# Row pitch of the two fp16 operand tables widened, with the views cut from them and a scratch tile re-placed

A Trainium2 kernel in raw Bass, reviewed for correctness before it was run.

## The reference

~~~python
import numpy as np
import jax
import jax.numpy as jnp
def _softmax(x, axis=-1):
    return jax.nn.softmax(x, axis=axis)
def _gelu(x):
    return jax.nn.gelu(x, approximate=True)
def _silu(x):
    return jax.nn.silu(x)
def _sigmoid(x):
    return jax.nn.sigmoid(x)
def _layernorm(x, axis=-1, eps=1e-05):
    m = jnp.mean(x, axis=axis, keepdims=True)
    v = jnp.var(x, axis=axis, keepdims=True)
    return (x - m) / jnp.sqrt(v + eps)
def _scatter_add(tgt, idx, src, axis=0):
    return tgt.at[idx].add(src)
def _segment_sum(src, seg, n):
    return jax.ops.segment_sum(src, seg, n)
kernel_name = 'mk_adj_resnorm_d2_adj_r2_572d19'
def setup_inputs(seed: int=0):
    np.random.seed(seed)
    _w = jnp.asarray
    def _rec_inputs():
        import jax
        import jax.numpy as jnp
        _gk = jax.random.key(seed)
        x = -0.0002928 + 1 * jax.random.normal(jax.random.fold_in(_gk, 1), (8192, 128), jnp.float32)
        _a = jax.random.bernoulli(jax.random.fold_in(_gk, 2), 0.00195312, (8192, 8192))
        _a = jnp.logical_or(_a, jnp.swapaxes(_a, -1, -2))
        _a = jnp.logical_or(_a, jnp.eye(8192, dtype=bool))
        adj = _a.astype(jnp.int32)
        return (x, adj)
    x, adj = _rec_inputs()
    def _L0_gnn_setup():
        import jax, jax.numpy as jnp
        import numpy as np
        N = 8192
        F_IN = 128
        F_OUT = 128
        key = jax.random.key(seed)
        k1, k2, k3 = jax.random.split(key, 3)
        x = jax.random.normal(k1, (N, F_IN), dtype=jnp.float32)
        adj = jax.random.randint(k2, (N, N), 0, 2, dtype=jnp.int32)
        stdv = np.sqrt(6.0 / (2 * F_IN + F_OUT)).astype(np.float32)
        weight = jax.random.uniform(k3, (2 * F_IN, F_OUT), dtype=jnp.float32, minval=-stdv, maxval=stdv)
        bias = jnp.zeros((F_OUT,), dtype=jnp.float32)
        return {'x': x, 'adj': adj, 'weight': weight, 'bias': bias}
    _L0_gnn_all = _L0_gnn_setup()
    _L0_gnn_in = {k: v for k, v in _L0_gnn_all.items() if k in ('weight', 'bias')}
    del _L0_gnn_all
    def _L1_gnn_setup():
        import jax, jax.numpy as jnp
        import numpy as np
        N, IN_DIM, OUT_DIM = (4096, 128, 128)
        key = jax.random.key(seed)
        k1, k2, k3, k4 = jax.random.split(key, 4)
        x = jax.random.normal(k1, (N, IN_DIM), dtype=jnp.float32)
        adj = jax.random.randint(k2, (N, N), 0, 2, dtype=jnp.int32)
        W = jax.random.normal(k3, (OUT_DIM, IN_DIM), dtype=jnp.float32) / np.sqrt(IN_DIM)
        a = jax.random.normal(k4, (2 * OUT_DIM,), dtype=jnp.float32) / np.sqrt(2 * OUT_DIM)
        return {'x': x, 'adj': adj, 'W': W, 'a': a}
    _L1_gnn_all = _L1_gnn_setup()
    _L1_gnn_in = {k: v for k, v in _L1_gnn_all.items() if k in ('W', 'a')}
    del _L1_gnn_all
    return {'x': x, 'adj': adj, 'L0_gnn_weight': _L0_gnn_in['weight'], 'L0_gnn_bias': _L0_gnn_in['bias'], 'L1_gnn_W': _L1_gnn_in['W'], 'L1_gnn_a': _L1_gnn_in['a']}
def reference(x, adj, L0_gnn_weight, L0_gnn_bias, L1_gnn_W, L1_gnn_a):
    import jax
    import jax.numpy as jnp
    def _L0_gnn_ref(x, adj, weight, bias):
        import jax, jax.numpy as jnp
        import numpy as np
        N = 8192
        F_IN = 128
        F_OUT = 128
        a = adj.astype(x.dtype)
        deg = jnp.sum(a, axis=1, keepdims=True)
        x1 = a @ x / deg
        n_x = jnp.concatenate([x1, x], axis=1)
        return n_x @ weight + bias
    def _L1_gnn_ref(x, adj, W, a):
        import jax, jax.numpy as jnp
        import numpy as np
        N, IN_DIM, OUT_DIM = (4096, 128, 128)
        h = jnp.einsum('ni,oi->no', x, W)
        out_dim = W.shape[0]
        a1, a2 = (a[:out_dim], a[out_dim:])
        e_i = h @ a1
        e_j = h @ a2
        e = e_i[:, None] + e_j[None, :]
        e = jnp.where(adj == 0, -jnp.inf, e)
        attn_weights = jax.nn.softmax(e, axis=1)
        h_new = attn_weights @ h
        return h_new
    x = _layernorm(x + _L0_gnn_ref(x, adj, L0_gnn_weight, L0_gnn_bias), axis=-1)
    x = _layernorm(x + _L1_gnn_ref(x, adj, L1_gnn_W, L1_gnn_a), axis=-1)
    return x
_drawn_inputs = setup_inputs
def setup_inputs(seed=0):
    import zlib
    import numpy as np
    out = dict(_drawn_inputs(seed))
    spreads = {'L0_gnn_bias': (0.0, 0.1)}
    factors = {}
    for name, (base, spread) in spreads.items():
        noise = np.random.default_rng([zlib.crc32(name.encode()), seed]).standard_normal(out[name].shape)
        drawn = base * np.exp(spread * noise) if base else spread * noise
        out[name] = jnp.asarray(drawn.astype(out[name].dtype))
    for name, factor in factors.items():
        out[name] = (out[name] * factor).astype(out[name].dtype)
    return out
~~~

## The kernel before

This version passed the check below.

Parts that the change does not touch are left out, as marked.

~~~python
import itertools
import math
from contextlib import ExitStack
import concourse.bass as bass
from concourse import mybir
def bass_two_graph_layers(
    nc: bass.Bass,
    x: bass.AP,
    adj: bass.AP,
    w0: bass.AP,
    b0: bass.AP,
    w1: bass.AP,
    a1: bass.AP,
    out: bass.AP,
):
    fp32, fp16, fp8 = mybir.dt.float32, mybir.dt.float16, mybir.dt.float8e4
    i32, u32 = mybir.dt.int32, mybir.dt.uint32
    ALU, ACT, AX = mybir.AluOpType, mybir.ActivationFunctionType, mybir.AxisListType
    N, F = x.shape
    P = 128
    QUAD = 32
    NQ = P // QUAD
    BYTES = 4
    JQ = N // NQ
    NB = JQ // (QUAD * BYTES)
    NBLK = NB * BYTES
    TILES = N // P
    GROUP = 4
    GROUPS = TILES // GROUP
    TW = NB * P
    SLOTS = 6
    CHECKS = 2
    QUARTERS = 4
    QBLK = NBLK // QUARTERS
    HCOLS = F + 1
    XCOLS = 2 * F + 2
    LO = F + 1
    COUNT = F
    FIRST_INLINE = 3
    EARLY = FIRST_INLINE * GROUP
    CATCH = 12
    CAUGHT = [2, 3, 3]
    CTILES = GROUP * len(CAUGHT)
    CWORDS = P * max(CAUGHT)
    def bands_of(g):
        return g - 1 if g >= FIRST_INLINE else 0
    def done_of(g):
        return bands_of(g) if g >= FIRST_INLINE else CAUGHT[g]
    XSCALE = 4096.0
    X_MAX, X_MIN = 15.0, 2.0 ** -14
    W_SHIFT = 8.0 * math.log(2.0)
    E_ABOVE = 3.0 * math.log(2.0)
    W_CAP = W_SHIFT + E_ABOVE + 0.01
    E_BELOW = 7.0
    W_NORM2 = 7.0
    EPS = 1e-5
    EDGE = [128.0, 128.0, 192.0, 144.0]
    KEPT_BIT = [4, 6, 2, 0]
    KEPT = [1 << bit for bit in KEPT_BIT]
    FOREIGN = 0x8A
    UNPACKED_BIT, UNPACKED = 4, 2.0 ** -5
    BIT_SCALE = [UNPACKED / edge for edge in EDGE]
    PAIRS = GROUPS // 2 - 1
    def every_byte(b):
        return b * 0x01010101
    turns = [(GROUP * 0 + c) for c in range(GROUP)]
    for g in range(1, GROUPS // 2):
        for c in range(GROUP):
            turns += [GROUP * g + c, GROUP * (GROUPS - g) + c]
    turns += [GROUP * (GROUPS // 2) + c for c in range(GROUP)]
    loads = []
    for t in turns:
        if t // GROUP not in loads:
            loads.append(t // GROUP)
    turn_of = {t: u for u, t in enumerate(turns)}
    VERDICT = 8
    order_of = {g: j for j, g in enumerate(loads)}
    def last_turn(j):
        return turn_of[GROUP * loads[j] + GROUP - 1]
    def store_of(g):
        return g // 2 if g < 2 * PAIRS else g - PAIRS
    def stored_bit(g, c):
        return KEPT_BIT[c] + (g % 2 if g < 2 * PAIRS else 0)
    STORES = store_of(GROUPS - 1) + 1
    KEEP_UNTIL = {1: 8, 0: 12}
    store_order = [2, 3, 1, 4, 5, 0, 6, 7, 8]
    stored_at = {n: place for place, n in enumerate(store_order)}
    packed_dram = nc.dram_tensor("packed_adj", (STORES, P, TW), u32, kind="Internal").ap()
    part_dram = nc.dram_tensor("partial_sums", (GROUPS, P, GROUP * HCOLS), fp32, kind="Internal").ap()
    h_dram = nc.dram_tensor("g_h_rows", (N, HCOLS), fp32, kind="Internal").ap()
    x1_dram = nc.dram_tensor("g_x1_rows", (N, F), fp32, kind="Internal").ap()
    e_dram = nc.dram_tensor("g_e_row", (TILES, P), fp32, kind="Internal").ap()
    adj_chunks = adj.rearrange("i (a j) -> (i a) j", a=NQ)
    x_quarters = x.rearrange("(a s b w c) f -> s a w b (c f)", a=NQ, s=QUARTERS, b=NB // QUARTERS, w=QUAD, c=BYTES)
    out_groups = out.rearrange("(a g w c) f -> g a w c f", a=NQ, w=QUAD, c=BYTES)
    adj_tiles = adj.rearrange("(t p) j -> t p j", p=P)
    x_tiles = x.rearrange("(t p) f -> t p f", p=P)
    h_tiles = h_dram.rearrange("(t p) f -> t p f", p=P)
    x1_tiles = x1_dram.rearrange("(t p) f -> t p f", p=P)
    e_tiles = e_dram.rearrange("t (p o) -> t p o", o=1)
    e_row = e_dram.rearrange("(o t) p -> o (t p)", o=1)
    out_tiles = out.rearrange("(t p) f -> t p f", p=P)
    ctx = ExitStack()
    with ctx:
        def sb(name, shape, dt):
            return ctx.enter_context(nc.sbuf_tensor(name, shape, dt))
        def ps(name):
            return ctx.enter_context(nc.psum_tensor(name, [P, 512], fp32))
        def sem(name):
            return ctx.enter_context(nc.semaphore(name))
        adj_in = sb("adj_in", [P, SLOTS, JQ], i32)
        edges = sb("edges", [P, 2, 2, JQ], fp8)
        edgesT = sb("edgesT", [P, 2, TW], u32)
        packed = sb("packed", [P, 2, TW], u32)
        parts0 = sb("parts0", [P, NBLK, XCOLS], fp16)
        parts1 = sb("parts1", [P, NBLK, XCOLS], fp16)
        x_all = sb("x_all", [P, NBLK, F], fp32)
        partial = sb("partial", [P, 2, GROUP, HCOLS], fp32)
        h_row = sb("h_row", [P, 2, GROUP, HCOLS], fp32)
        stray = sb("stray", [P, TW // CHECKS], u32)
        agg_lo = sb("agg_lo", [P, HCOLS], fp32)
        agg = sb("agg", [P, F], fp32)
        part_lo = sb("part_lo", [P, HCOLS], fp32)
        zsum = part_lo
        z = sb("z", [P, 2, F], fp32)
        xT_late = sb("xT_late", [P, GROUP, P], fp32)
        catT = xT_late[:, 0:2, :].rearrange("p c i -> p (c i)")
        x1T = sb("x1T", [P, P], fp32)
        stats = sb("stats", [P, 2, 6], fp32)
        mean_var = sb("mean_var", [P, 2, 2], fp32)
        std = sb("std", [P, 2], fp32)
        rstd = sb("rstd", [P, 2], fp32)
        eps = sb("eps", [P, 1], fp32)
        rcount = sb("rcount", [P, 1], fp32)
        e_all = sb("e_all", [P, TILES], fp32)
        w0_sb = sb("w0_sb", [P, 2, F], fp32)
        w0_self = sb("w0_self", [P, F], fp32)
        w1_sb = sb("w1_sb", [P, F], fp32)
        w1T = sb("w1T", [P, HCOLS], fp32)
        a2_sb = sb("a2_sb", [P, 1], fp32)
        bias = sb("bias", [P, F], fp32)
        ident = sb("ident", [P, P], fp32)
        ones = sb("ones", [1, P], fp32)
        chunk = sb("chunk", [P, 1], u32)
        x_big = sb("x_big", [P, NBLK], fp32)
        gate = sb("gate", [P, 8], fp32)
        okay = sb("okay", [P, 4], fp32)
        top = sb("top", [1, 4], fp32)
        verdict = sb("verdict", [1, 4], fp32)
        flag = sb("flag", [1, 1], i32)
        shift = sb("shift", [P, 1], fp32)
        top_row = sb("top_row", [P, 1], fp32)
        adj_flat = adj_in[:, :, :].rearrange("p s j -> p (s j)")
        packed_in = adj_flat[:, 0:4 * TW].bitcast(u32).rearrange("p (s w) -> p s w", s=4)
        part_in = adj_flat[:, 4 * TW:4 * TW + 5 * GROUP * HCOLS].bitcast(fp32).rearrange("p (s n) -> p s n", s=5)
        y_out = edges[:, :, :, :].rearrange("p h r j -> p (h r j)").bitcast(fp32)\
            .rearrange("p (s c f) -> p s c f", s=4, c=GROUP)
        words_of_turn = [edgesT[:, 0, :], edgesT[:, 1, :], packed[:, 1, :], packed[:, 0, :]]
        def late_blocks(first, last):
            return parts1[:, first:last, :].rearrange("p n f -> p (n f)").bitcast(u32)
        words_of_pair = [late_blocks(48, 64)[:, 0:TW], late_blocks(32, 48)[:, 0:TW]] + [packed[:, 1, :]] * (PAIRS - 2)
        CBLOCK = 20
        late = late_blocks(CBLOCK, 32)
        sizes = [2 * CWORDS, GROUP * HCOLS, HCOLS]
        ends = list(itertools.accumulate(sizes))
        c_words = late[:, 0:ends[0]].rearrange("p (k w) -> p k w", k=2)
        c_part = late[:, ends[0]:ends[1]].bitcast(fp32).rearrange("p (c f) -> p c f", c=GROUP)
        c_lo = late[:, ends[1]:ends[2]].bitcast(fp32)
        g_adj = adj_flat[:, 0:N]
        g_rows = x_all[:, :, :].rearrange("p n f -> p (n f)")
        g_mat = parts1[:, :, :].rearrange("p n f -> p (n f)").bitcast(fp32).rearrange("p (n f) -> p n f", f=HCOLS)
        g_e = parts0[:, :, :].rearrange("p n f -> p (n f)").bitcast(fp32)[:, 0:N]
        g_blockT = edgesT[:, 0, 0:8 * P].bitcast(fp32).rearrange("p (s i) -> p s i", s=2)
        g_x = xT_late[:, 2, :]
        g_x1_row = xT_late[:, 3, :]
        g_h_row = h_row[:, 0, 0, :]
        g_y = y_out[:, 0, 0, :]
        ps_agg = [ps("ps_agg0"), ps("ps_agg1")]
        ps_part = ps("ps_part")
        ps_catT = ps("ps_catT")
        ps_y = ps("ps_y")
        ps_x1T = ps("ps_x1T")
        ps_h = ps("ps_h")
        ps_small = ps("ps_small")
        sums = [ps_agg[0], ps_agg[1], ps_part, ps_y]
        ps_caught = ps_small
        xT = partial[:, :, :, :].rearrange("p s c f -> p (s c f)")[:, 0:2 * GROUP * P]\
            .rearrange("p (s c i) -> p s c i", s=2, c=GROUP)
        ps_xT = [ps_catT, ps_x1T]
        ps_u = [ps_y, ps_h]
        ps_v = [ps_part, ps_agg[1]]
        ps_xT_late, ps_v_late = ps_catT, ps_y
        g_banks = [ps_agg[1], ps_small]
        s_xfirst = sem("x_first_words_landed")
        s_x = [sem(f"x_landed{s}") for s in range(QUARTERS)]
        s_xp = [sem(f"x_lower_landed{s}") for s in range(QUARTERS)]
        s_const = sem("w0_landed")
        s_bias = sem("bias_landed")
        s_const1 = sem("w1_and_a_landed")
        s_fill = sem("constants_filled")
        s_id = sem("ident_cleared")
        s_w1T = sem("w1T_done")
        s_w1Tc = sem("w1T_copied")
        s_hi0 = sem("u_hi_made")
        s_lo0 = sem("u_lo_made")
        s_xbig = sem("u_extremes_made")
        s_norm = sem("w_norm_made")
        s_adj = [sem(f"adj_landed{s}") for s in range(SLOTS)]
        s_chunk = sem("chunk_numbers_made")
        s_conv = sem("quarter_converted")
        s_tr = sem("quarter_transposed")
        s_check = sem("checked")
        s_pack = sem("tile_packed")
        s_joined = sem("pair_joined")
        s_pkst = sem("packed_stored")
        s_agg = sem("agg_summed")
        s_rdeg = sem("rdegree_made")
        s_aglo = sem("agg_lo_scaled")
        s_part = sem("partial_summed")
        s_partlo = sem("partial_lo_scaled")
        s_partk = sem("partial_made")
        s_partst = sem("partial_stored")
        s_self = sem("w0_self_made")
        s_xT = sem("xT_done")
        s_xTc = [sem("even_xT_copied"), sem("odd_xT_copied")]
        s_u = sem("u_done")
        s_v = sem("v_done")
        s_vkept = sem("v_kept")
        s_xTl = sem("late_xT_done")
        s_xTlc = sem("late_xT_copied")
        s_z = sem("z_made")
        s_bn = sem("bn_made")
        s_stats = sem("stats_made")
        s_std = sem("std_made")
        s_rstd = sem("rstd_made")
        s_x1 = sem("x1_made")
        s_x1T = sem("x1T_done")
        s_x1Tc = sem("x1T_copied")
        s_h = sem("h_done")
        s_hc = sem("h_copied")
        s_max0 = sem("max_made")
        s_max0T = sem("max_transposed")
        s_top0 = sem("band0_max_made")
        s_neg = sem("shift_made")
        s_bc = sem("shift_broadcast")
        s_shift = sem("shift_copied")
        s_e = sem("e_kept")
        s_exponent = sem("exponents_made")
        s_w = sem("weights_made")
        s_wh = sem("weighted_made")
        s_hi1 = sem("weighted_hi_made")
        s_lo1 = sem("weighted_lo_made")
        s_gate = sem("gates_made")
        s_redT = sem("gates_transposed")
        s_top = sem("extremes_made")
        s_vord = sem("verdict_steps")
        s_flag = sem("flag_made")
        s_cunp = sem("caught_words_unpacked")
        s_csum = sem("caught_summed")
        s_clo = sem("caught_lo_copied")
        s_ckept = sem("caught_kept")
        s_cst = sem("caught_stored")
        s_pkld = [sem(f"packed_landed{s}") for s in range(5)]
        s_partld = [sem(f"partial_landed{s}") for s in range(5)]
        s_unp = sem("unpacked")
        s_sum1 = sem("sum1_done")
        s_padd = sem("partial_added")
        s_sum1r = sem("sum1_read")
        s_rden = sem("rdenominator_made")
        s_z1 = sem("z1_made")
        s_bn1 = sem("bn1_made")
        s_st1 = sem("stats1_made")
        s_std1 = sem("std1_made")
        s_rstd1 = sem("rstd1_made")
        s_out = sem("out_made")
        s_outst = [sem(f"out_stored{s}") for s in range(4)]
# ... lines 277 to 317 left out
        FIRST_AFTER = [4, 6, 8, 10, 12, 14]
        WARM = [6, 8]
        AHEAD = 2
        def late_group(t):
            return t + 1 if AHEAD <= t + 1 < GROUPS else None
        def contract(eng, bank, words, moving, blocks, first, last):
            rows = words.bitcast(fp8).rearrange("p (b i c) -> p b c i", i=P, c=BYTES)
            cols = moving.shape[2]
            for n in blocks:
                done = eng.matmul(bank[:, 0:cols], rows[:, n // BYTES, n % BYTES, :], moving[:, n, :],
                                  start=(n == first), stop=(n == last))
            return done
        def general_loop(eng, step):
# ... lines 331 to 345 left out
        ALL_STORED = [16 * NQ * sum(1 for j in range(GROUPS - 1) if j % 4 == s) for s in range(4)]
# ... lines 347 to 349 left out
        def load_x(eng, s, a, landed):
            first = 1 if s == 0 else 0
            eng.dma_start(x_all[QUAD * a:QUAD * (a + 1), QBLK * s + BYTES * first:QBLK * (s + 1), :]
                          .rearrange("p (b c) f -> p b (c f)", c=BYTES), x_quarters[s, a][:, first:, :])\
                .then_inc(landed, 16)
        def store_last_rows(eng, a):
# ... lines 356 to 359 left out
        def _(sp):
# ... lines 361 to 444 left out
            with sp.Else():
                def step(layer, t):
                    g_before(sp, layer, t)
                    if isinstance(t, int) and layer == 0:
                        sp.wait_ge(s_sum1, TILES)
                        sp.dma_start(g_mat[:, :, 0:F], x.rearrange("(n p) f -> p n f", p=P)).then_inc(g_matl, 16)
                    if isinstance(t, int) and layer == 1:
                        sp.wait_ge(g_hst, 48 * TILES)
                        sp.dma_start(g_mat[:, :, 0:F], h_dram[:, 0:F].rearrange("(n p) f -> p n f", p=P))\
                            .then_inc(g_matl, 16)
                        sp.dma_start(g_e, e_row.to_broadcast([P, N])).then_inc(g_matl, 16)
# ... lines 456 to 459 left out
        def _(act):
# ... lines 461 to 495 left out
            def copy_h(t):
                act.wait_ge(s_h, t + 1)
                wait(act, s_lo1, t // GROUP - 1)
                act.activation(h_row[:, t // GROUP % 2, t % GROUP, :], ps_h[:, 0:HCOLS], ACT.Copy).then_inc(s_hc, 1)
            def deviation(t):
                act.wait_ge(s_stats, t + 1)
# ... lines 502 to 507 left out
            def weighted_hi(g):
# ... lines 509 to 511 left out
                for n in KEEP_UNTIL:
                    if g == KEEP_UNTIL[n]:
                        act.wait_ge(s_pkst, 16 * (stored_at[n] + 1))
                act.activation(parts1[:, GROUP * g:GROUP * (g + 1), 0:HCOLS], h_row[:, g % 2, :, :], ACT.Copy)\
                    .then_inc(s_hi1, 1)
            for j in range(GROUPS + 1):
# ... lines 518 to 555 left out
            store_last_rows(act, 3)
            act.wait_ge(s_flag, 1)
            general = act.value_load(flag[0:1, 0:1], min_val=0, max_val=1)
            with act.If(general == 0):
                pass
            with act.Else():
                def step(layer, t):
                    u = TILES * layer + t
                    if layer == 1:
                        act.wait_ge(g_masked, t + 1)
                        act.activation(g_rows, g_rows, ACT.Exp, bias=shift[:, :]).then_inc(g_exp, 1)
                    for c in range(NBLK // 4):
                        act.wait_ge(g_T, NBLK // 4 * u + c + 1)
                        wait(act, g_used, NBLK // 4 * u + c - 1)
                        act.activation(g_blockT[:, c % 2, :], g_banks[c % 2][:, :], ACT.Copy).then_inc(g_Tc, 1)
                    if layer == 0:
                        act.wait_ge(g_catT, t + 1)
                        act.activation(catT[:, :], ps_catT[:, 0:2 * P], ACT.Copy).then_inc(g_catTc, 1)
                    act.wait_ge(g_stats, u + 1)
                    act.activation(std[:, 0:1], mean_var[:, 0, 1:2], ACT.Sqrt, bias=eps[:, :]).then_inc(g_std, 1)
                    if layer == 0:
                        act.wait_ge(g_x1T, t + 1)
                        act.activation(x1T[:, :], ps_x1T[:, 0:P], ACT.Copy).then_inc(g_x1Tc, 1)
                        act.wait_ge(g_h, t + 1)
                        wait(act, g_hst, 48 * t)
                        act.activation(g_h_row, ps_h[:, 0:HCOLS], ACT.Copy).then_inc(g_hc, 1)
                general_loop(act, step)
        @block.tensor
        def _(pe):
            def transpose_x(j):
                if j == 0:
                    pe.wait_ge(s_xfirst, 16 * NQ)
                elif j < QUARTERS:
                    pe.wait_ge(s_x[0], 16 * NQ)
                else:
                    pe.wait_ge(s_x[j // QUARTERS], 16 * 2)
                    pe.wait_ge(s_xp[j // QUARTERS], 16 * 2)
                wait(pe, s_xTc[j % 2], j // 2)
                for c in range(GROUP):
                    last = pe.transpose(ps_xT[j % 2][:, c * P:(c + 1) * P], x_all[:, GROUP * j + c, :], ident[:, :])
                last.then_inc(s_xT, 1)
            def dense(j):
                pe.wait_ge(s_xTc[j % 2], j // 2 + 1)
                wait(pe, s_lo0, j - 1)
                for c in range(GROUP):
                    last = pe.matmul(ps_u[j % 2][:, c * F:(c + 1) * F], xT[:, j % 2, c, :], w0_sb[:, 0, :],
                                     start=True, stop=True)
                last.then_inc(s_u, 1)
            def dense_self(j):
                if j == 0:
                    pe.wait_ge(s_self, 1)
                for c in range(GROUP):
                    last = pe.matmul(ps_v[j][:, c * F:(c + 1) * F], xT[:, j, c, :], w0_self[:, :],
                                     start=True, stop=True)
                last.then_inc(s_v, 1)
            def late_transpose_x(j):
                wait(pe, s_xTlc, j - AHEAD)
                for c in range(GROUP):
                    last = pe.transpose(ps_xT_late[:, c * P:(c + 1) * P], x_all[:, GROUP * j + c, :], ident[:, :])
                last.then_inc(s_xTl, 1)
            def late_dense_self(j):
                pe.wait_ge(s_xTlc, j - AHEAD + 1)
                pe.wait_ge(s_vkept, j)
                for c in range(GROUP):
                    last = pe.matmul(ps_v_late[:, c * F:(c + 1) * F], xT_late[:, c, :], w0_self[:, :],
                                     start=True, stop=True)
                last.then_inc(s_v, 1)
            pe.wait_ge(s_fill, 1)
            for j in range(GROUPS + 1):
                for _ in range(WARM[j] if j < len(WARM) else 0):
                    pe.transpose(ps_small[:, 0:P], ident[:, :], ident[:, :])
                if j < GROUPS:
                    transpose_x(j)
                if j == 1:
                    pe.wait_ge(s_const, 16)
                if j > 0:
                    dense(j - 1)
                if 0 < j <= AHEAD:
                    dense_self(j - 1)
            pe.wait_ge(s_const1, 16 * 2)
            pe.transpose(ps_small[:, 0:P], w1_sb[:, :], ident[:, :])
            pe.matmul(ps_small[:, F:F + 1], w1_sb[:, :], a2_sb[:, :], start=True, stop=True).then_inc(s_w1T, 1)
            def first_layer(t):
                pe.wait_ge(s_tr, NQ * (t + 1))
                wait(pe, s_z, t - 1)
                if t == 0:
                    pe.wait_ge(s_lo0, GROUPS)
                if t == 1:
                    pe.wait_ge(s_vkept, AHEAD)
                contract(pe, ps_agg[t % 2], edgesT[:, t % 2, :], parts0[:, :, 0:2 * F + 1],
                         range(NBLK), 0, NBLK - 1).then_inc(s_agg, 1)
            def transpose_x1(t):
                pe.wait_ge(s_x1, t + 1)
                wait(pe, s_x1Tc, t)
                pe.transpose(ps_x1T[:, 0:P], x_all[:, t, :], ident[:, :]).then_inc(s_x1T, 1)
            def hidden(t):
                if t == 0:
                    pe.wait_ge(s_w1Tc, 1)
                pe.wait_ge(s_x1Tc, t + 1)
                wait(pe, s_hc, t)
                pe.matmul(ps_h[:, 0:HCOLS], x1T[:, :], w1T[:, 0:HCOLS], start=True, stop=True).then_inc(s_h, 1)
            def second_layer_inline(t):
                bands = bands_of(t // GROUP)
                pe.wait_ge(s_lo1, bands)
                wait(pe, s_partk, t - EARLY)
                contract(pe, ps_part, edgesT[:, t % 2, :], parts1, range(0, bands * GROUP), 0, bands * GROUP - 1)\
                    .then_inc(s_part, 1)
            def caught(i):
                blocks = GROUP * CAUGHT[i // GROUP]
                if i == 0:
                    pe.wait_ge(s_shift, 1)
                pe.wait_ge(s_cunp, i + 1)
                wait(pe, s_ckept, i)
                contract(pe, ps_caught, c_words[:, i % 2, :], parts1, range(blocks), 0, blocks - 1).then_inc(s_csum, 1)
            def second_layer(u, blocks):
                first = GROUP * done_of(turns[u] // GROUP)
                last = contract(pe, sums[u % 4], words_of_turn[u % 4], parts1, blocks, first, NBLK - 1)
                if blocks[-1] == NBLK - 1:
                    last.then_inc(s_sum1, 1)
            for t in range(TILES):
                if on(t, 3):
                    transpose_x1(t - 3)
                if late_group(t) is not None:
                    late_transpose_x(late_group(t))
                first_layer(t)
                if on(t, 3):
                    hidden(t - 3)
                if late_group(t) is not None:
                    late_dense_self(late_group(t))
                if inline(t):
                    second_layer_inline(t)
                if catching(t):
                    caught(t - CATCH)
                if t == 7:
                    pe.wait_ge(s_max0, 1)
                    pe.transpose(ps_small[0:1, 0:P], gate[:, 7:8], ident[:, :]).then_inc(s_max0T, 1)
                if t == 8:
                    pe.wait_ge(s_neg, 1)
                    pe.matmul(ps_small[:, 0:1], ones[0:1, :], verdict[0:1, 2:3], start=True, stop=True)\
                        .then_inc(s_bc, 1)
            FIRST = GROUP * done_of(0)
            READY = GROUP * (GROUPS - 2)
            pe.wait_ge(s_lo1, GROUPS - 2)
            pe.wait_ge(s_unp, 1)
            pe.wait_ge(s_z, TILES - 1)
            transpose_x1(TILES - 3)
            second_layer(0, range(FIRST, FIRST + 8))
            hidden(TILES - 3)
            transpose_x1(TILES - 2)
            second_layer(0, range(FIRST + 8, FIRST + 16))
            hidden(TILES - 2)
            transpose_x1(TILES - 1)
            second_layer(0, range(FIRST + 16, FIRST + 24))
            hidden(TILES - 1)
            second_layer(0, range(FIRST + 24, READY))
            pe.wait_ge(s_unp, 2)
            pe.wait_ge(s_z, TILES)
            second_layer(1, range(FIRST, READY))
            pe.wait_ge(s_unp, 3)
            pe.wait_ge(s_partk, TILES - EARLY)
            second_layer(2, range(FIRST, READY))
            pe.wait_ge(s_lo1, GROUPS - 1)
            for u in range(3):
                second_layer(u, range(READY, READY + GROUP))
            pe.wait_ge(s_lo1, GROUPS)
            for u in range(3):
                second_layer(u, range(READY + GROUP, NBLK))
            for u in range(3, TILES):
                pe.wait_ge(s_unp, u + 1)
                wait(pe, s_sum1r, u - 3)
                second_layer(u, range(GROUP * done_of(turns[u] // GROUP), NBLK))
                if u == VERDICT:
                    pe.wait_ge(s_gate, 1)
                    for c in range(3):
                        last = pe.transpose(ps_small[0:1, c * P:(c + 1) * P], gate[:, c:c + 1], ident[:, :])
                    last.then_inc(s_redT, 1)
            pe.wait_ge(s_flag, 1)
            general = pe.value_load(flag[0:1, 0:1], min_val=0, max_val=1)
            with pe.If(general == 0):
                pass
            with pe.Else():
                pe.wait_ge(s_sum1r, TILES)
                def step(layer, t):
                    u = TILES * layer + t
                    pe.wait_ge(g_made, u + 1)
                    if isinstance(t, int):
                        pe.wait_ge(g_matl, 16 * (1 + 2 * layer))
                        pe.wait_ge(g_ones, 1)
                    def blocks_product(c):
                        pe.wait_ge(g_Tc, NBLK // 4 * u + c + 1)
                        for b in range(4):
                            n = 4 * c + b
                            last = pe.matmul(ps_agg[0][:, 0:HCOLS], g_blockT[:, c % 2, b * P:(b + 1) * P],
                                             g_mat[:, n, :], start=(n == 0), stop=(n == NBLK - 1))
                        last.then_inc(g_used, 1)
                    for c in range(NBLK // 4):
                        wait(pe, g_Tc, NBLK // 4 * u + c - 1)
                        for b in range(4):
                            n = 4 * c + b
                            last = pe.transpose(g_banks[c % 2][:, b * P:(b + 1) * P], g_rows[:, n * P:(n + 1) * P],
                                                ident[:, :])
                        last.then_inc(g_T, 1)
                        if c > 0:
                            blocks_product(c - 1)
                    blocks_product(NBLK // 4 - 1)
                    if layer == 0:
                        pe.wait_ge(g_agg, t + 1)
                        pe.wait_ge(g_xrow, 16 * (t + 1))
                        pe.transpose(ps_catT[:, 0:P], agg[:, :], ident[:, :])
                        pe.transpose(ps_catT[:, P:2 * P], g_x, ident[:, :]).then_inc(g_catT, 1)
                        pe.wait_ge(g_catTc, t + 1)
                        pe.matmul(ps_y[:, 0:F], catT[:, 0:P], w0_sb[:, 0, :], start=True, stop=False)
                        pe.matmul(ps_y[:, 0:F], catT[:, P:2 * P], w0_sb[:, 1, :],
                                  start=False, stop=True).then_inc(g_ysum, 1)
                        pe.wait_ge(g_x1, t + 1)
                        pe.transpose(ps_x1T[:, 0:P], g_x1_row, ident[:, :]).then_inc(g_x1T, 1)
                        pe.wait_ge(g_x1Tc, t + 1)
                        pe.matmul(ps_h[:, 0:HCOLS], x1T[:, :], w1T[:, 0:HCOLS], start=True, stop=True)\
                            .then_inc(g_h, 1)
                general_loop(pe, step)
        @block.vector
        def _(dve):
# ... lines 778 to 806 left out
            def transpose(t, r):
# ... lines 808 to 811 left out
                src = edges[:, r // 2, r % 2, :].bitcast(u32).rearrange("p (b w) -> p b w", b=NB)
                dst = edgesT[:, t % 2, :].rearrange("p (b r i) -> p r b i", b=NB, r=NQ)
                dve.transpose(dst[:, r], src).then_inc(s_tr, 1)
            def pack(t):
                g, c = t // GROUP, t % GROUP
                dve.wait_ge(s_tr, NQ * (t + 1))
                bits, word = edgesT[:, t % 2, :], packed[:, g % 2, :]
                if c == 0:
                    if g % 2 == 0 or g // 2 - 1 in KEEP_UNTIL:
# ... lines 821 to 871 left out
            def keep_partial(t):
                g, c = t // GROUP, t % GROUP
                dve.wait_ge(s_part, t - EARLY + 1)
                wait(dve, s_partk, t - EARLY)
                dve.tensor_scalar(part_lo[:, :], ps_part[:, LO:LO + HCOLS], BIT_SCALE[c], None, ALU.mult)\
                    .then_inc(s_partlo, 1)
                dve.wait_ge(s_partlo, t - EARLY + 1)
                if c == 0:
                    wait(dve, s_partst, 16 * (g - FIRST_INLINE - 1))
                dve.scalar_tensor_tensor(partial[:, g % 2, c, :], ps_part[:, 0:HCOLS], BIT_SCALE[c], part_lo[:, :],
                                         ALU.mult, ALU.add).then_inc(s_partk, 1)
            def exponents(g):
# ... lines 884 to 894 left out
            def weighted_lo(g):
                blk = slice(GROUP * g, GROUP * (g + 1))
                dve.wait_ge(s_hi1, g + 1)
                dve.tensor_tensor(parts1[:, blk, LO:LO + HCOLS], h_row[:, g % 2, :, :], parts1[:, blk, 0:HCOLS],
                                  ALU.subtract).then_inc(s_lo1, 1)
            def first_max():
# ... lines 901 to 977 left out
            def unpack_caught(i):
                k, c = i // GROUP, i % GROUP
                words = slice(0, P * CAUGHT[k])
                if c == 0:
                    dve.wait_ge(s_joined, store_of(k) + 1)
                wait(dve, s_csum, i - 1)
                one_tile(c_words[:, i % 2, words], words_of_pair[store_of(k)][:, words], k, c).then_inc(s_cunp, 1)
            def keep_caught(i):
                dve.wait_ge(s_csum, i + 1)
                wait(dve, s_ckept, i)
                if i % GROUP == 0:
                    wait(dve, s_cst, 16 * (i // GROUP))
                dve.tensor_copy(c_lo[:, :], ps_caught[:, LO:LO + HCOLS]).then_inc(s_clo, 1)
                dve.wait_ge(s_clo, i + 1)
                dve.tensor_tensor(c_part[:, i % GROUP, :], ps_caught[:, 0:HCOLS], c_lo[:, :], ALU.add)\
                    .then_inc(s_ckept, 1)
            def unpack(u):
# ... lines 995 to 1016 left out
                else:
                    dve.wait_ge(s_sum1, u - 3)
                one_tile(words_of_turn[u % 4][:, words], source[:, words], g, c).then_inc(s_unp, 1)
            def sum_rows(u):
                t = turns[u]
                g, c = t // GROUP, t % GROUP
                bank = sums[u % 4]
                wait(dve, s_z1, u)
                s = part_slot(order_of[g])
                if c == 0:
                    dve.wait_ge(s_partld[s], 16 * partials_in_slot(order_of[g]))
                dve.wait_ge(s_sum1, u + 1)
                dve.tensor_tensor(zsum[:, :], bank[:, LO:LO + HCOLS], part_in[:, s, c * HCOLS:(c + 1) * HCOLS],
                                  ALU.add).then_inc(s_padd, 1)
                dve.wait_ge(s_padd, u + 1)
                dve.tensor_tensor(zsum[:, :], bank[:, 0:HCOLS], zsum[:, :], ALU.add).then_inc(s_sum1r, 1)
            def denominator(u):
                dve.wait_ge(s_sum1r, u + 1)
# ... lines 1035 to 1135 left out
            with dve.Else():
                dve.wait_ge(s_out, TILES)
                def step(layer, t):
# ... lines 1139 to 1149 left out
                    else:
# ... lines 1151 to 1157 left out
                        dve.scalar_tensor_tensor(g_rows, g_adj, 0.0, g_rows, ALU.not_equal, ALU.mult)\
                            .then_inc(g_made, 1)
                    dve.wait_ge(g_used, NBLK // 4 * (u + 1))
                    dve.wait_ge(g_xrow, 16 * (u + 1))
                    link(dve.reciprocal(rcount[:, :], ps_agg[0][:, COUNT:COUNT + 1]))
                    if layer == 0:
                        dve.tensor_scalar(agg[:, :], ps_agg[0][:, 0:F], rcount[:, :], None, ALU.mult)\
                            .then_inc(g_agg, 1)
                        dve.wait_ge(g_ysum, t + 1)
# ... lines 1167 to 1186 left out
        def _(pool):
# ... lines 1188 to 1215 left out
            with pool.Else():
                pool.wait_ge(s_sum1, TILES)
                pool.memset(g_mat[:, :, F:F + 1], 1.0).then_inc(g_ones, 1)
                def step(layer, t):
                    if layer == 0:
# ... lines 1221 to 1229 left out
_INS = ['x', 'adj', 'L0_gnn_weight', 'L0_gnn_bias', 'L1_gnn_W', 'L1_gnn_a']
def kernel(**inputs):
# ... lines 1232 to 1237 left out
    for name in _INS:
        a = _np.ascontiguousarray(inputs[name])
        arrays[f"in_{name}_dram"] = a
        args.append(nc.dram_tensor(f"in_{name}_dram", a.shape, _mybir.dt.from_np(a.dtype), kind="ExternalInput").ap())
    out_shape = inputs['x'].shape
    args.append(nc.dram_tensor("out_0_dram", out_shape, _mybir.dt.float32, kind="ExternalOutput").ap())
# ... lines 1244 to 1247 left out
~~~

## The change

Each block row of `parts0` and `parts1` grows from 258 to 264 fp16 values, so every row begins on a 16-byte line of SBUF. The second layer's matmuls take a new view, `weighted_rows`, which keeps the 258 columns in use and leaves out the padding. The general path's `g_mat` is cut to the 64 × 129 words it needs. To pay for the padding, `agg` stops being its own tensor and becomes the second half of `z`.

~~~diff
--- before.py
+++ after.py
@@ -32,9 +32,9 @@
     CHECKS = 2
     QUARTERS = 4
     QBLK = NBLK // QUARTERS
     HCOLS = F + 1
-    XCOLS = 2 * F + 2
+    XCOLS = 2 * F + 8
     LO = F + 1
     COUNT = F
     FIRST_INLINE = 3
     EARLY = FIRST_INLINE * GROUP
@@ -118,12 +118,12 @@
         partial = sb("partial", [P, 2, GROUP, HCOLS], fp32)
         h_row = sb("h_row", [P, 2, GROUP, HCOLS], fp32)
         stray = sb("stray", [P, TW // CHECKS], u32)
         agg_lo = sb("agg_lo", [P, HCOLS], fp32)
-        agg = sb("agg", [P, F], fp32)
         part_lo = sb("part_lo", [P, HCOLS], fp32)
         zsum = part_lo
         z = sb("z", [P, 2, F], fp32)
+        agg = z[:, 1, :]
         xT_late = sb("xT_late", [P, GROUP, P], fp32)
         catT = xT_late[:, 0:2, :].rearrange("p c i -> p (c i)")
         x1T = sb("x1T", [P, P], fp32)
         stats = sb("stats", [P, 2, 6], fp32)
@@ -154,8 +154,9 @@
         packed_in = adj_flat[:, 0:4 * TW].bitcast(u32).rearrange("p (s w) -> p s w", s=4)
         part_in = adj_flat[:, 4 * TW:4 * TW + 5 * GROUP * HCOLS].bitcast(fp32).rearrange("p (s n) -> p s n", s=5)
         y_out = edges[:, :, :, :].rearrange("p h r j -> p (h r j)").bitcast(fp32)\
             .rearrange("p (s c f) -> p s c f", s=4, c=GROUP)
+        weighted_rows = parts1[:, :, 0:2 * HCOLS]
         words_of_turn = [edgesT[:, 0, :], edgesT[:, 1, :], packed[:, 1, :], packed[:, 0, :]]
         def late_blocks(first, last):
             return parts1[:, first:last, :].rearrange("p n f -> p (n f)").bitcast(u32)
         words_of_pair = [late_blocks(48, 64)[:, 0:TW], late_blocks(32, 48)[:, 0:TW]] + [packed[:, 1, :]] * (PAIRS - 2)
@@ -167,9 +168,10 @@
         c_part = late[:, ends[0]:ends[1]].bitcast(fp32).rearrange("p (c f) -> p c f", c=GROUP)
         c_lo = late[:, ends[1]:ends[2]].bitcast(fp32)
         g_adj = adj_flat[:, 0:N]
         g_rows = x_all[:, :, :].rearrange("p n f -> p (n f)")
-        g_mat = parts1[:, :, :].rearrange("p n f -> p (n f)").bitcast(fp32).rearrange("p (n f) -> p n f", f=HCOLS)
+        g_mat = parts1[:, :, :].rearrange("p n f -> p (n f)").bitcast(fp32)[:, 0:NBLK * HCOLS]\
+            .rearrange("p (n f) -> p n f", f=HCOLS)
         g_e = parts0[:, :, :].rearrange("p n f -> p (n f)").bitcast(fp32)[:, 0:N]
         g_blockT = edgesT[:, 0, 0:8 * P].bitcast(fp32).rearrange("p (s i) -> p s i", s=2)
         g_x = xT_late[:, 2, :]
         g_x1_row = xT_late[:, 3, :]
@@ -657,20 +659,20 @@
             def second_layer_inline(t):
                 bands = bands_of(t // GROUP)
                 pe.wait_ge(s_lo1, bands)
                 wait(pe, s_partk, t - EARLY)
-                contract(pe, ps_part, edgesT[:, t % 2, :], parts1, range(0, bands * GROUP), 0, bands * GROUP - 1)\
+                contract(pe, ps_part, edgesT[:, t % 2, :], weighted_rows, range(0, bands * GROUP), 0, bands * GROUP - 1)\
                     .then_inc(s_part, 1)
             def caught(i):
                 blocks = GROUP * CAUGHT[i // GROUP]
                 if i == 0:
                     pe.wait_ge(s_shift, 1)
                 pe.wait_ge(s_cunp, i + 1)
                 wait(pe, s_ckept, i)
-                contract(pe, ps_caught, c_words[:, i % 2, :], parts1, range(blocks), 0, blocks - 1).then_inc(s_csum, 1)
+                contract(pe, ps_caught, c_words[:, i % 2, :], weighted_rows, range(blocks), 0, blocks - 1).then_inc(s_csum, 1)
             def second_layer(u, blocks):
                 first = GROUP * done_of(turns[u] // GROUP)
-                last = contract(pe, sums[u % 4], words_of_turn[u % 4], parts1, blocks, first, NBLK - 1)
+                last = contract(pe, sums[u % 4], words_of_turn[u % 4], weighted_rows, blocks, first, NBLK - 1)
                 if blocks[-1] == NBLK - 1:
                     last.then_inc(s_sum1, 1)
             for t in range(TILES):
                 if on(t, 3):
~~~

## The check

The check is the build for the chip, then a run in the instruction-level simulator with its race detector on. The run must end, and the outputs must be finite and agree with the reference within bounds. The ways it can end:

A. it passes
B. a data race: two accesses to the same memory (SBUF, PSUM or DRAM) that nothing orders, a PSUM bank conflict among them
C. a semaphore race: a wait that different increments can meet, or an increment or clear that is not ordered with a wait and can change what the wait sees
D. deadlock or hang: instructions wait on each other for ever, whether the build finds the cycle, the simulator stops, or the run times out
E. NaN or inf turns up in an output or on the way
F. wrong values: finite, but they differ from the reference by more than the check allows
G. a read of memory that was never written or still holds another tile's data, or an access out of bounds
H. the build refuses the kernel: no space, an operand or instruction that the hardware rules do not allow, or a check of the builder such as low-precision accumulation
I. the chip stops the program with an error

## The review, before the run

**SBUF space.** This is the riskiest place. With N = 8192, NBLK is 64 and TW is 2048.
- `parts0` and `parts1` each grow from 64·258·2 = 33024 to 33792 bytes per partition, 1536 together. Dropping `agg` returns 512.
- Summing every visible `sb(...)` gives 211208 bytes before and 212232 after.
- Rounding each tensor up to 32 bytes adds about 408, giving 212640. The Trainium skill's SBUF page leaves 224 − 16 = 208 KiB, or 212992 bytes.
- About 350 bytes remain, enough for a few small constants. Keeping `agg` separate would have overflowed at 213152.
- A coarser rounding of 64 bytes would not fit. This is the place that deserves the least trust.

**Matmul width.** `contract` takes `cols = moving.shape[2]`.
- Passing `parts1` whole would now stream 264 columns, six of them never written or holding other data.
- The three callers, `second_layer_inline`, `caught` and `second_layer`, all pass `weighted_rows = parts1[:, :, 0:2 * HCOLS]`, which is 258 columns.
- `first_layer` already slices `parts0[:, :, 0:2 * F + 1]`. No caller is left over.
- The hi write covers columns 0–128 and the lo write 129–257, so every column read is written. 258 fp32 outputs fit one PSUM bank.

**Packed words parked in `parts1`.** `late_blocks(48, 64)` and `late_blocks(32, 48)` are now 2112 words, cut to 2048.
- Their 8192 bytes cover 15.5 blocks of 528 bytes, against 15.9 of 516. Both touch all sixteen blocks.
- `weighted_hi` waits on `s_pkst` at groups 8 and 12, the first group of each region, so that order still covers the whole region.
- `unpack_caught` reads at most 384 words, which stay in the region's first three blocks.

**Caught area.** `late_blocks(20, 32)` is 1584 words, and the ends are 768, 1284 and 1413.
- `c_words` lies in blocks 20–25, `c_part` in 25–29 and `c_lo` in 29–30.
- At pitch 516 the same block numbers come out. Waits placed by weighted group therefore guard the same data, and no new overlap appears.

**Bitcasts and shapes.** Every block start is a multiple of 528 bytes, so the u32 and fp32 views stay aligned and of whole length.
- `g_mat` takes 8256 of 8448 words, and 8256 = 64·129, so the rearrange divides.
- `g_e` takes 8192 of 8448 words.
- `weighted_rows[:, n, :]` has unit step.

**`agg` over `z[:, 1, :]`.** `z` is created before the alias, and `agg[:, :]` indexes a [P, F] view as `catT[:, :]` already does.
- The visible uses of `agg` are only in the general branch: the DVE write with `g_agg`, then the PE transpose after `pe.wait_ge(g_agg, t + 1)`.
- The DVE enters that branch after `dve.wait_ge(s_out, TILES)`, so the fast path's use of `z` is over.
- The fast path's first-layer chain has semaphores for `s_rdeg`, `s_aglo` and `s_z`, with no step for a separate `agg`. A hidden use there is unlikely in code that gives its visible same-engine DVE dependencies a semaphore each.
- The branch shows index 0 for `mean_var` and `std`, so its `z` is most likely half 0. Even if it used half 1 after `g_ysum`, the transpose of `agg` would already be done.
- The given inputs should leave the flag at 0, so this branch should be built but not run.

**Semaphores.** No increment or wait is changed, so counts over all 64 tiles stand as in the passing version.

**PSUM banks.** Banks, columns and start/stop flags are the same.

**Numerics.** The same values reach the same columns and are summed in the same order. The odd LO column is 2-byte aligned, as before, which is legal for fp16.

Closed: stale or unwritten columns, out-of-bounds views, and overlap between parked words and weighted rows. Left open: the exact allocator limit and the code not shown.

Chances: A 87%, B 2%, C 0.5%, D 0.5%, E 1%, F 1%, G 2%, H 5.5%, I 0.5%.

Forecast: A.

## The result

The version passed the check. It also gave the right result on a Trainium2 chip.

## An earlier try

An earlier version of this change read memory that it had not written, or went out of bounds:

~~~text
RuntimeError: Attempt to read data for sbuf tensor parts1 (id: 11) accessed memory that's partially uninitialized
~~~

From that version to this one:

~~~diff
--- before.py
+++ after.py
@@ -149,18 +149,19 @@
         verdict = sb("verdict", [1, 4], fp32)
         flag = sb("flag", [1, 1], i32)
         shift = sb("shift", [P, 1], fp32)
         top_row = sb("top_row", [P, 1], fp32)
         adj_flat = adj_in[:, :, :].rearrange("p s j -> p (s j)")
         packed_in = adj_flat[:, 0:4 * TW].bitcast(u32).rearrange("p (s w) -> p s w", s=4)
         part_in = adj_flat[:, 4 * TW:4 * TW + 5 * GROUP * HCOLS].bitcast(fp32).rearrange("p (s n) -> p s n", s=5)
         y_out = edges[:, :, :, :].rearrange("p h r j -> p (h r j)").bitcast(fp32)\
             .rearrange("p (s c f) -> p s c f", s=4, c=GROUP)
+        weighted_rows = parts1[:, :, 0:2 * HCOLS]
         words_of_turn = [edgesT[:, 0, :], edgesT[:, 1, :], packed[:, 1, :], packed[:, 0, :]]
         def late_blocks(first, last):
             return parts1[:, first:last, :].rearrange("p n f -> p (n f)").bitcast(u32)
         words_of_pair = [late_blocks(48, 64)[:, 0:TW], late_blocks(32, 48)[:, 0:TW]] + [packed[:, 1, :]] * (PAIRS - 2)
         CBLOCK = 20
         late = late_blocks(CBLOCK, 32)
         sizes = [2 * CWORDS, GROUP * HCOLS, HCOLS]
         ends = list(itertools.accumulate(sizes))
         c_words = late[:, 0:ends[0]].rearrange("p (k w) -> p k w", k=2)
@@ -653,30 +654,30 @@
                 if t == 0:
                     pe.wait_ge(s_w1Tc, 1)
                 pe.wait_ge(s_x1Tc, t + 1)
                 wait(pe, s_hc, t)
                 pe.matmul(ps_h[:, 0:HCOLS], x1T[:, :], w1T[:, 0:HCOLS], start=True, stop=True).then_inc(s_h, 1)
             def second_layer_inline(t):
                 bands = bands_of(t // GROUP)
                 pe.wait_ge(s_lo1, bands)
                 wait(pe, s_partk, t - EARLY)
-                contract(pe, ps_part, edgesT[:, t % 2, :], parts1, range(0, bands * GROUP), 0, bands * GROUP - 1)\
+                contract(pe, ps_part, edgesT[:, t % 2, :], weighted_rows, range(0, bands * GROUP), 0, bands * GROUP - 1)\
                     .then_inc(s_part, 1)
             def caught(i):
                 blocks = GROUP * CAUGHT[i // GROUP]
                 if i == 0:
                     pe.wait_ge(s_shift, 1)
                 pe.wait_ge(s_cunp, i + 1)
                 wait(pe, s_ckept, i)
-                contract(pe, ps_caught, c_words[:, i % 2, :], parts1, range(blocks), 0, blocks - 1).then_inc(s_csum, 1)
+                contract(pe, ps_caught, c_words[:, i % 2, :], weighted_rows, range(blocks), 0, blocks - 1).then_inc(s_csum, 1)
             def second_layer(u, blocks):
                 first = GROUP * done_of(turns[u] // GROUP)
-                last = contract(pe, sums[u % 4], words_of_turn[u % 4], parts1, blocks, first, NBLK - 1)
+                last = contract(pe, sums[u % 4], words_of_turn[u % 4], weighted_rows, blocks, first, NBLK - 1)
                 if blocks[-1] == NBLK - 1:
                     last.then_inc(s_sum1, 1)
             for t in range(TILES):
                 if on(t, 3):
                     transpose_x1(t - 3)
                 if late_group(t) is not None:
                     late_transpose_x(late_group(t))
                 first_layer(t)
                 if on(t, 3):
~~~

## Which parts matter

Each of these was run through the same check:

- the change without its part at lines 36 to 36 (from `XCOLS = 2 * F + 2`) of the kernel before: passed the check
- the change without its part at lines 122 to 122 (from `agg = sb("agg", [P, F], fp32)`) of the kernel before: was refused by the build ("AssertionError: ran out of SBUF while allocating tensor x_big (dt.float32[128, 64]); need 256B, have 188B (base=229156, top=229344) /   line 1247, in kernel: bass_two_graph_layers(nc, *args) /   line 146, in bass_two_graph_layers: x_big = sb("x_big", [P, NBLK], fp32)")
- the change without its part at lines 661 to 672 (from `contract(pe, ps_part, edgesT[:, t % 2, :], parts1, range(0, bands * GR`) of the kernel before: read memory that it had not written, or went out of bounds ("RuntimeError: Attempt to read data for sbuf tensor parts1 (id: 11) accessed memory that's partially uninitialized")

## Why

**Columns the second layer reads.** `contract` sizes the matmul by `cols = moving.shape[2]`, so the row pitch reaches TensorE unless the caller cuts it. `weighted_rows = parts1[:, :, 0:2 * HCOLS]` cuts it to 258 columns. `weighted_hi` writes columns 0–128 and `weighted_lo` writes `LO:LO + HCOLS`, columns 129–257, so every column read has a writer. `pe.wait_ge(s_lo1, bands)` and its fellows order the reads.

The small slip was to leave `parts1` whole in the three callers. Then each matmul streams 264 columns, and columns 258–263 of the first blocks have no writer. The earlier try and the run without that part both ended in "Attempt to read data for sbuf tensor parts1 (id: 11) accessed memory that's partially uninitialized".

The first layer was never exposed to this, because it already passes `parts0[:, :, 0:2 * F + 1]`. With the narrow pitch kept and the other edits in place the kernel also passes: at 258 columns `weighted_rows` is the whole row.

**SBUF space.** The two tables grow by 2 · 64 · 6 · 2 = 1536 bytes per partition. `agg = z[:, 1, :]` gives back 512, and it is needed. With `agg` as its own tensor the build refused `x_big`: 256 bytes needed, 188 left, base 229156, top 229344.

The printed base fits tensors that start on 32-byte multiples, since `chunk` would start at 229152. On that reading, removing `agg` lets the last tensor, `top_row`, end at 229124. That leaves 220 bytes.

**`agg` over `z`.** The visible uses of `agg` are in the general branch. The DVE writes it with `g_agg`, and the PE reads it after `pe.wait_ge(g_agg, t + 1)`. The DVE's first step in that branch is `dve.wait_ge(s_out, TILES)`. Some lines that use `z` are left out. No run shown says whether the general branch was executed, so its new overlap is not settled by a run.

**Words parked in `parts1`.** `late_blocks(48, 64)` and `late_blocks(32, 48)` are 2112 words each, cut to 2048.
- 8192 bytes at 528 per block touch all sixteen blocks, as they did at 516.
- The `s_pkst` waits at groups 8 and 12, which begin at blocks 32 and 48, therefore still guard the whole of each region.
- `unpack_caught` reads at most 384 words, 1536 bytes, inside three blocks at either pitch.
- The caught area ends at words 768, 1284 and 1413. Divided by 132 or by 129, these fall in blocks 25, 29 and 30.

A wider pitch leaves these ends in the same block or moves them into an earlier one. A padding wide enough to carry one of them into an earlier group's blocks would still leave it in block 20 or later, where the caught area begins. This was not run.

**`g_mat`.** The padded table holds 8448 fp32 words, which 129 does not divide. The cut `[:, 0:NBLK * HCOLS]` gives 8256 = 64 · 129. Without the cut the rearrange should fail while the kernel is built; not run.

**What stays the same.** No semaphore count, PSUM bank or start/stop flag changes. No run shown says whether the wider pitch makes the kernel faster.

## On a chip

The chip run gave the right result, so the layout works on hardware for the path that was taken. The code branches on `flag`, and no run shown says that the general branch, where `agg` now shares `z`, was taken. The Trainium skill's SBUF page describes 16-byte lines, which bears on speed; no timing is shown.

## The review in hindsight

The forecast was right. The deciding step was "The three callers, `second_layer_inline`, `caught` and `second_layer`, all pass `weighted_rows`". It follows the shape from `cols = moving.shape[2]` back to every caller, and that is where the earlier try failed. The statement that a separate `agg` "would have overflowed" was also borne out by the build.

One number was too generous. "About 350 bytes remain" takes the whole 208 KiB as free for the kernel's tensors. The build's top of 229344 is 32 bytes under 224 KiB. Its base fits a start 128 bytes above 16 KiB, if every tensor starts on a 32-byte multiple. That leaves 160 bytes fewer than assumed, 192 by the review's own way of counting. The conclusion held, but by a thinner margin than stated.

## What to carry to other kernels

When a row pitch is padded, search for every consumer that takes its width from the tensor's shape and give it a view of the used columns; one caller passing the whole tensor can read bytes nobody wrote. Count SBUF to the last tensor, with alignment and a reserve for what the builder takes, because a few bytes per row times many rows can push a small tensor at the end out of space. Recompute which blocks each flat or bitcast view touches, and compare them with the waits that guard those blocks.
